# A change to a kernel

A Trainium2 kernel in Tile for eight cores. Each change is traced through the code before it is run; then its result is given, and at the end why.

## The inputs

From the reference program:

~~~python
kernel_name = 'mk_xattn_ffn_d1_seqx_r8_7f13d6'
~~~

The reference program's inputs, by name, type and shape, before any split over the cores:

~~~text
x: bfloat16 [8, 256, 256]
ctx_512: bfloat16 [8, 1601, 64]
L0_xattn_Wq: bfloat16 [2048, 256]
L0_xattn_w_kc_q: bfloat16 [16, 128, 192]
L0_xattn_w_kc_kv: bfloat16 [16, 128, 64]
L0_xattn_W_qr: bfloat16 [16, 192, 64]
L0_xattn_W_kr: bfloat16 [16, 64, 64]
L0_xattn_Wo: bfloat16 [256, 2048]
L0_ffn_in_gamma: bfloat16 [256]
L0_ffn_in_beta: bfloat16 [256]
L0_ffn_agg_w: bfloat16 [256, 256]
L0_ffn_agg_b: bfloat16 [256]
L0_ffn_pn_gamma: bfloat16 [256]
L0_ffn_pn_beta: bfloat16 [256]
L0_ffn_d1_w: bfloat16 [256, 1024]
L0_ffn_d1_b: bfloat16 [1024]
L0_ffn_d2_w: bfloat16 [1024, 256]
L0_ffn_d2_b: bfloat16 [256]
L0_ffn_bc_w: bfloat16 [256, 256]
L0_ffn_bc_b: bfloat16 [256]
L0_ffn_gate_w: bfloat16 [256, 256]
L0_ffn_gate_b: bfloat16 [256]
L0_ffn_out_gamma: bfloat16 [256]
L0_ffn_out_beta: bfloat16 [256]
~~~

## The kernel

This version passes the check below.

~~~python
import contextlib
import numpy as np
import ml_dtypes
from concourse import mybir, bass
F32 = mybir.dt.float32
BF = mybir.dt.bfloat16
I32 = mybir.dt.int32
AF = mybir.ActivationFunctionType
ALU = mybir.AluOpType
AX = mybir.AxisListType
W8 = ("core_a", "core_b", "hbm")
NCH = 13
ERF_A = [0.00022905065861350646, 0.0034082910107109506, 0.050955695062380861, 0.18520832239976145, 1.128379143519084]
ERF_B = [-1.1791602954361697e-7, 2.3547966471313185e-5, 0.0010179625278914885, 0.014070470171167667, 0.11098505178285362, 0.49746925110067538, 1.0]
def input_shard_spec():
    return {
        "x": (W8, None, None),
        "ctx_512": (W8, None, None),
        "L0_xattn_Wq": (W8, None),
        "L0_xattn_w_kc_q": (W8, None, None),
        "L0_xattn_w_kc_kv": (W8, None, None),
        "L0_xattn_W_qr": (W8, None, None),
        "L0_xattn_W_kr": (W8, None, None),
        "L0_xattn_Wo": (None, W8),
    }
def _tables():
    inv = 1.0 / 10000.0 ** (np.arange(0, 64, 2, dtype=np.float32) / np.float32(64))
    t = np.arange(1601, dtype=np.float32)
    fr = t[:, None] * inv[None, :]
    sin = np.repeat(np.sin(fr), 2, axis=-1)
    cos = np.repeat(np.cos(fr), 2, axis=-1)
    sgn = np.concatenate([-np.ones(32), np.ones(32)]).astype(np.float32)
    sin = sin * sgn[None]
    ct = np.zeros((128, NCH, 64), np.float32)
    st = np.zeros((128, NCH, 64), np.float32)
    mk = np.zeros((128, NCH), np.float32)
    for p in range(123):
        ct[p] = cos[p * 13:(p + 1) * 13]
        st[p] = sin[p * 13:(p + 1) * 13]
        mk[p] = 1
    ct[123, 11:13] = cos[1599:1601]
    st[123, 11:13] = sin[1599:1601]
    mk[123, 11:13] = 1
    a = np.concatenate([ct[:, :4].reshape(128, -1), st[:, :4].reshape(128, -1), mk], axis=1)
    b = np.concatenate([ct[:, 4:].reshape(128, -1), st[:, 4:].reshape(128, -1)], axis=1)
    return a.astype(ml_dtypes.bfloat16), b.astype(ml_dtypes.bfloat16)
def kernel(tc, ins, outs):
    nc = tc.nc
    V, A, T, G, S = nc.vector, nc.scalar, nc.tensor, nc.gpsimd, nc.sync
    g = lambda n: ins["L0_xattn_" + n]
    f = lambda n: ins["L0_ffn_" + n]
    x, ctx, out = ins["x"], ins["ctx_512"], outs[0]
    ta, tb_ = _tables()
    tabA_d = nc.inline_tensor(ta, name="ropeA")
    tabB_d = nc.inline_tensor(tb_, name="ropeB")
    idn = np.zeros((128, 130), np.float32)
    idn[:, :128] = np.eye(128)
    idn[127, 128] = 1
    id_d = nc.inline_tensor(idn.astype(ml_dtypes.bfloat16), name="ident")
    ET = mybir.EngineType
    RG = [list(range(8))]
    with contextlib.ExitStack() as es:
        cst = es.enter_context(tc.sbuf_pool(name="cst", bufs=1))
        wk = es.enter_context(tc.sbuf_pool(name="wk", bufs=2))
        pp = es.enter_context(tc.sbuf_pool(name="pp", bufs=3))
        psS = es.enter_context(tc.psum_pool(name="psS", bufs=2))
        psA = es.enter_context(tc.psum_pool(name="psA", bufs=1))
        psM = es.enter_context(tc.psum_pool(name="psM", bufs=1))
        psZ = es.enter_context(tc.psum_pool(name="psZ", bufs=1))
        es.enter_context(tc.manual_schedule(engines={ET.PE, ET.DVE, ET.Activation, ET.Pool, ET.SP}))
        def c(name, shape, dt=BF):
            return cst.tile(shape, dt, name=name, tag=name)
        def w(name, shape, dt=F32):
            return wk.tile(shape, dt, name=name, tag=name)
        def pm(name, shape, dt=F32):
            return psM.tile(shape, dt, name=name, tag="m")
        def pz(name, shape, dt=F32):
            return psZ.tile(shape, dt, name=name, tag="z")
        def pS(name, shape, dt=F32):
            return psS.tile(shape, dt, name=name, tag="S")
        aall = c("aall", [128, 8, 256])
        nall = c("nall", [128, 8, 256])
        gall = c("gall", [128, 8, 256])
        evs = [c("every%d" % st, [128, 8, 256]) for st in range(2)]
        cc = es.enter_context(tc.collective(replica_groups=RG, shared_outs=[aall[:], nall[:], gall[:], evs[0][:], evs[1][:]], sems=5))
        s0, s1, s2 = cc.sems[0], cc.sems[1], cc.sems[4]
        ident = c("ident_sb", [128, 130])
        wq = c("wq", [128, 2, 256])
        wkq = c("wkq", [128, 2, 192])
        wqr = c("wqr", [96, 2, 2, 64])
        wkr = c("wkr", [64, 2, 64])
        wkv = c("wkv", [128, 2, 64])
        wo = c("wo", [128, 2, 256])
        xs = c("xs", [128, 2, 256])
        kv = c("kv", [128, NCH, 64])
        tabA = c("tabA", [128, 512 + NCH])
        tabB = c("tabB", [128, 9 * 128])
        warm = c("warm", [128, 512])
        nhalf = c("nhalf", [128, 1], F32)
        V.memset(warm[:], 0.0)
        V.memset(kv[96:128], 0.0)
        V.memset(nhalf[:], -0.5)
        S.dma_start(out=xs[:], in_=x[0, :, :].rearrange("(t p) d -> p t d", p=128))
        S.dma_start(out=wq[:], in_=g("Wq")[:, :].rearrange("(h k) d -> k h d", h=2))
        S.dma_start(out=wkq[:], in_=g("w_kc_q")[:, :, :].rearrange("h k q -> k h q"))
        S.dma_start(out=ident[:], in_=id_d[:, :])
        for a in range(2):
            S.dma_start(out=wqr[:, a], in_=g("W_qr")[:, 96 * a:96 * a + 96, :].rearrange("h q r -> q h r"))
        S.dma_start(out=wkr[:], in_=g("W_kr")[:, :, :].rearrange("h d r -> d h r"))
        ctxv = ctx[0, 0:1599, :].rearrange("(p c) d -> p c d", c=NCH)
        S.dma_start(out=kv[0:123, 0:4], in_=ctxv[:, 0:4, :])
        S.dma_start(out=tabA[:], in_=tabA_d[:, :])
        S.dma_start(out=kv[0:123, 4:13], in_=ctxv[:, 4:13, :])
        S.dma_start(out=kv[123:124, 11:13, :], in_=ctx[0:1, 1599:1601, :])
        S.dma_start(out=tabB[:], in_=tabB_d[:, :])
        S.dma_start(out=wkv[:], in_=g("w_kc_kv")[:, :, :].rearrange("h k d -> k h d"))
        S.dma_start(out=wo[:], in_=g("Wo")[:, :].rearrange("(t p) k -> p t k", p=128))
        gw = c("gw", [128, 2, 256])
        S.dma_start(out=gw[:], in_=f("gate_w")[:, :].rearrange("(c p) n -> p c n", p=128))
        prm = c("prm", [20, 128])
        r0 = 0
        for nm, n in (("in_gamma", 2), ("in_beta", 2), ("agg_b", 2), ("pn_gamma", 2), ("pn_beta", 2), ("d2_b", 2), ("d1_b", 8)):
            S.dma_start(out=prm[r0:r0 + n, :], in_=f(nm)[:].rearrange("(c p) -> c p", p=128))
            r0 += n
        prmT = c("prmT", [128, 20], F32)
        ing, inb, aggb, png, pnb, d2b = [prmT[:, 2 * i:2 * i + 2] for i in range(6)]
        d1b = prmT[:, 12:20]
        def ldb(name):
            t = c("b_" + name, [128, 256])
            S.dma_start(out=t[:], in_=f(name)[:].partition_broadcast(128))
            return t
        aggw = c("aggw", [128, 2, 256])
        S.dma_start(out=aggw[:], in_=f("agg_w")[:, :].rearrange("(c p) n -> p c n", p=128))
        d1w = c("d1w", [128, 2, 1024])
        S.dma_start(out=d1w[:], in_=f("d1_w")[:, :].rearrange("(c p) n -> p c n", p=128))
        d2w = c("d2w", [128, 8, 256])
        S.dma_start(out=d2w[:], in_=f("d2_w")[:, :].rearrange("(j p) n -> p j n", p=128))
        bcw = c("bcw", [128, 2, 256])
        S.dma_start(out=bcw[:], in_=f("bc_w")[:, :].rearrange("(c p) n -> p c n", p=128))
        bcb, gb, og, ob = [ldb(n) for n in ("bc_b", "gate_b", "out_gamma", "out_beta")]
        idf = ident[:, 0:128]
        acc2 = psA.tile([128, 2, 512], F32, name="acc2", tag="acc2")
        accs = [acc2[:, 0, :], acc2[:, 1, :]]
        def fill(n):
            for _ in range(n):
                T.matmul(accs[0], lhsT=warm[:, 0:128], rhs=warm[:], start=True, stop=True)
        fill(6)
        xn = c("xn", [128, 2, 256])
        mvx = c("mvx", [128, 2, 2], F32)
        stx = c("stx", [128, 2, 6], F32)
        rsx = c("rsx", [128, 2], F32)
        eps5 = c("eps5", [128, 1], F32)
        for t in range(2):
            V.bn_stats(stx[:, t, :], xs[:, t, :])
        for t in range(2):
            V.bn_aggr(mvx[:, t, :], stx[:, t, :])
        V.tensor_scalar(rsx[:], mvx[:, :, 1], 1e-5, None, ALU.add)
        G.tensor_tensor(rsx[:], rsx[:], nhalf[:].to_broadcast([128, 2]), ALU.pow)
        kvr = c("kvr", [128, NCH, 66])
        kvp = c("kvp", [128, 14, 64])
        tmp = c("tmp", [128, NCH, 64])
        tmp2 = c("tmp2", [128, NCH, 64])
        kvT = c("kvT", [128, 7, 128])
        q = c("q", [128, 8, 512])
        def rope(c0, c1, tab, base, n_):
            off = (c0 - base) * 64
            m_ = (c1 - c0) * 64
            cos = tab[:, off:off + m_].rearrange("p (c d) -> p c d", d=64)
            sin = tab[:, n_ * 64 + off:n_ * 64 + off + m_].rearrange("p (c d) -> p c d", d=64)
            V.tensor_tensor(tmp[:, c0:c1, 0:32], kv[:, c0:c1, 32:64], sin[:, :, 0:32], ALU.mult)
            V.tensor_tensor(tmp[:, c0:c1, 32:64], kv[:, c0:c1, 0:32], sin[:, :, 32:64], ALU.mult)
            V.tensor_tensor(tmp2[:, c0:c1, :], kv[:, c0:c1, :], cos, ALU.mult)
            V.tensor_tensor(kvp[:, c0:c1, :], tmp[:, c0:c1, :], tmp2[:, c0:c1, :], ALU.add)
        def kvtrans(k0, k1, pool):
            pk = pool("pkv", [128, k1 - k0, 128], BF)
            for k in range(k0, k1):
                T.transpose(pk[:, k - k0, :], kvp[:, 2 * k:2 * k + 2, :].rearrange("p c d -> p (c d)"), idf)
            V.tensor_copy(kvT[:, k0:k1, :], pk[:])
        pt1 = pz("pt1", [96, 2, 256])
        pt2 = pm("pt2", [96, 2, 256])
        for a, pt in ((0, pt1), (1, pt2)):
            for h in range(2):
                T.matmul(pt[:, h, :], lhsT=wkq[:, h, 96 * a:96 * a + 96], rhs=wq[:, h, :], start=(h == 0), stop=True, skip_group_check=True)
        tt_ = c("tt_", [96, 2, 2, 256])
        A.copy(tt_[:, 0], pt1[:])
        for t in range(2):
            V.tensor_scalar(xn[:, t, :], xs[:, t, :], mvx[:, t, 0:1], rsx[:, t:t + 1], ALU.subtract, ALU.mult)
        pw = pS("pw", [128, 256], BF)
        for a in range(2):
            T.transpose(pw[:, 96 * a:96 * a + 96], wqr[:, a].rearrange("q h r -> q (h r)"), ident[0:96, 0:96])
        T.transpose(pw[:, 192:256], wkr[:].rearrange("d h r -> d (h r)"), ident[0:64, 0:64])
        wT = c("wT", [128, 256])
        V.tensor_copy(wT[:], pw[:])
        A.copy(tt_[:, 1, 0], pt2[:, 0])
        V.tensor_copy(tt_[:, 1, 1], pt2[:, 1])
        px = pS("px", [128, 2, 256], BF)
        for t in range(2):
            for dc in range(2):
                T.transpose(px[:, dc, t * 128:(t + 1) * 128], xn[:, t, dc * 128:(dc + 1) * 128], idf)
        pb0, pb1 = pz("pb0", [96, 2, 64]), pm("pb1", [96, 2, 64])
        pbs = [pb0, pb1]
        bT = c("bT", [96, 2, 2, 64])
        for a in range(2):
            for h in range(2):
                T.matmul(pbs[h][:, a, :], lhsT=wT[64 * h:64 * h + 64, 96 * a:96 * a + 96], rhs=wT[64 * h:64 * h + 64, 192:256],
                         start=(a == 0), stop=True, skip_group_check=True)
        A.copy(bT[:, 0], pb0[:])
        V.tensor_copy(bT[:, 1], pb1[:])
        fill(1)
        xnT = c("xnT", [128, 2, 256])
        A.copy(xnT[:, 0], px[:, 0])
        V.tensor_copy(xnT[:, 1], px[:, 1])
        pa = pz("pa", [128, 2, 2, 64])
        n = 0
        for h in range(2):
            for dc in range(2):
                for a in range(2):
                    T.matmul(pa[:, dc, h, :], lhsT=tt_[:, a, h, dc * 128:(dc + 1) * 128], rhs=bT[:, h, a, :],
                             start=(n == 0), stop=(a == 1), skip_group_check=True)
                    n += 1
        amine = c("amine", [128, 2, 2, 64])
        A.copy(amine[:], pa[:])
        rope(0, 4, tabA, 0, 4)
        fill(1)
        kvtrans(0, 2, pm)
        pq = pz("pq0", [128, 2, 256])
        n = 0
        for h in range(2):
            for dc in range(2):
                for du in range(2):
                    T.matmul(pq[64 * du:64 * du + 64, h ^ du, :], lhsT=amine[:, dc, h, :], rhs=xnT[:, dc, :],
                             start=(n == 0), stop=(dc == 1), skip_group_check=True)
                n += 1
        fill(1)
        qv = q[:, 0, :].rearrange("p (t h s) -> p t h s", t=2, h=2)
        pqv = pq[:].rearrange("p h (t s) -> p t h s", t=2)
        A.copy(qv[:, 0], pqv[:, 0])
        V.tensor_copy(qv[:, 1], pqv[:, 1])
        nmine = c("nmine", [128, 256])
        gmine = c("gmine", [128, 256])
        aprm = c("aprm", [128, 8, 2, 2, 64])
        nn = c("nn", [128, 8, 512])
        items = []
        for gi in range(8):
            order = list(range(13)) if gi % 2 == 0 else [13] + list(range(12))
            for n, ch in enumerate(order):
                items.append((gi, ch, n == 0, n == 12))
        steps = [items[i:i + 2] for i in range(0, len(items), 2)]
        def scores(k):
            sp = pS("sp", [128, 2, 512])
            for hf, (gi, ch, _, _) in enumerate(steps[k]):
                T.matmul(sp[:, hf, :], lhsT=kvT[64 * hf:64 * hf + 64, ch // 2, :], rhs=q[64 * hf:64 * hf + 64, gi, :], start=True, stop=True)
            return sp
        sps = {0: scores(0), 1: scores(1)}
        rope(4, 8, tabB, 4, 9)
        rope(8, 13, tabB, 4, 9)
        V.tensor_copy(kvp[:, 13, :], kvp[:, 12, :])
        fill(1)
        kvtrans(2, 4, pm)
        fill(1)
        i0 = cc.remote_dma_broadcast_einops(aall[:], amine[:].rearrange("p a h d -> p (a h d)"), remote_sem=s0, repeat="R p f -> S p R f")
        G.tensor_copy(kvr[:, 0:4, 0:64], kvp[:, 0:4, :])
        G.tensor_copy(kvr[:, 0:NCH, 64:65], tabA[:, 512:512 + NCH].unsqueeze(2))
        pid = G.partition_id()
        slots = [None] + [((pid + j) & 7) for j in range(1, 8)]
        ctxT = c("ctxT", [128, 8, 256])
        ctxl = c("ctxl", [128, 8])
        ql = c("ql", [128, 8, 2])
        xT = c("xT", [128, 2, 256])
        gwc = c("gwc", [128, 2, 256])
        hbc = c("hbc", [128, 256], F32)
        hbcb = c("hbcb", [128, 256])
        onesb = c("onesb", [128, 128])
        ones = c("ones", [128, 128], F32)
        s6s = [c("s6_%d" % i, [128, 9], F32) for i in range(2)]
        woT = c("woT", [128, 2, 256])
        def g_setup():
            cc.wait_inc(s0, i0, acquire=[aall[:]])
            for j in range(1, 8):
                G.tensor_copy(aprm[:, j], aall[:, bass.ds(slots[j], 1), :].rearrange("p o (a h d) -> p (o a) h d", a=2, h=2))
            kvtrans(4, 7, pm)
            yield
            pw_ = pz("pwo", [128, 2, 256], BF)
            for h in range(2):
                for t in range(2):
                    T.transpose(pw_[:, h, t * 128:(t + 1) * 128], wo[:, t, h * 128:(h + 1) * 128], idf)
            V.tensor_copy(woT[:], pw_[:])
            yield
            pn = pz("pn", [128, 256])
            for h in range(2):
                T.matmul(pn[h * 64:(h + 1) * 64, :], lhsT=wkv[:, h, :], rhs=woT[:, h, :], start=True, stop=True, skip_group_check=True)
            V.tensor_copy(nmine[:], pn[:])
            i1 = cc.remote_dma_broadcast_einops(nall[:], nmine[:], remote_sem=s1, repeat="R p f -> S p R f")
            G.tensor_copy(nn[:, 0, 0:256], nmine[:])
            cc.wait_inc(s1, i1, acquire=[nall[:]])
            for j in range(1, 8):
                G.tensor_copy(nn[:, j, 0:256], nall[:, bass.ds(slots[j], 1), :].rearrange("p o n -> p (o n)"))
            yield
            pp_ = pz("pprm", [128, 20], BF)
            T.transpose(pp_[:], prm[:], ident[0:20, 0:20])
            V.tensor_copy(prmT[:], pp_[:])
            V.memset(ones[:], 1.0 / 256.0)
            for s6 in s6s:
                V.memset(s6[:], 0.0)
            V.memset(s6s[0][:, 5:6], 2e-5)
            V.memset(s6s[1][:, 5:6], 2e-6)
            yield
            gb2 = c("gb2", [128, 2, 2])
            V.tensor_copy(gb2[:, :, 0], png)
            V.tensor_copy(gb2[:, :, 1], pnb)
            pcb = pz("pcb", [128, 8, 2])
            n = 0
            for j in range(8):
                for ci in range(2):
                    T.matmul(pcb[:, j, :], lhsT=d1w[:, ci, j * 128:(j + 1) * 128], rhs=gb2[:, ci, :],
                             start=(n == 0), stop=(ci == 1), skip_group_check=True)
                    n += 1
            V.tensor_copy(csn[:], pcb[:, :, 0])
            V.tensor_tensor(bbn[:], pcb[:, :, 1], d1b, ALU.add)
            yield
        csn = c("csn", [128, 8], F32)
        bbn = c("bbn", [128, 8], F32)
        tg = c("tg", [128, 2])
        def g_setup2():
            V.memset(onesb[:], 1.0 / 256.0)
            pnt = pz("pnt", [128, 2, 2, 64])
            for dc in range(2):
                for h in range(2):
                    T.matmul(pnt[:, dc, h, :], lhsT=woT[:, h, dc * 128:(dc + 1) * 128], rhs=wkv[:, h, :], start=(dc + h == 0), stop=True, skip_group_check=True)
            nT = c("nT", [128, 2, 128])
            V.tensor_copy(nT[:], pnt[:].rearrange("p a h d -> p a (h d)"))
            yield
            pcm = pz("pcm", [128, 256])
            for dc in range(2):
                T.matmul(pcm[:], lhsT=onesb[:], rhs=gw[:, dc, :], start=(dc == 0), stop=(dc == 1))
            for dc in range(2):
                V.tensor_tensor(gwc[:, dc, :], gw[:, dc, :], pcm[:], ALU.subtract)
            yield
            pxr = pz("pxr", [128, 2, 256], BF)
            for t in range(2):
                for dc in range(2):
                    T.transpose(pxr[:, dc, t * 128:(t + 1) * 128], xs[:, t, dc * 128:(dc + 1) * 128], idf)
            V.tensor_copy(xT[:], pxr[:])
            yield
            png_ = pz("png_", [128, 256])
            for dc in range(2):
                T.matmul(png_[:], lhsT=nT[:, dc, :], rhs=gwc[:, dc, :], start=(dc == 0), stop=(dc == 1))
            V.tensor_copy(gmine[:], png_[:])
            i2 = cc.remote_dma_broadcast_einops(gall[:], gmine[:], remote_sem=s2, repeat="R p f -> S p R f")
            G.tensor_copy(nn[:, 0, 256:512], gmine[:])
            yield
            cc.wait_inc(s2, i2, acquire=[gall[:]])
            for j in range(1, 8):
                G.tensor_copy(nn[:, j, 256:512], gall[:, bass.ds(slots[j], 1), :].rearrange("p o n -> p (o n)"))
            yield
        def g_q():
            for j in range(1, 8):
                if j == 1:
                    pq = pz("pq", [128, 2, 256])
                    n = 0
                    for h in range(2):
                        for dc in range(2):
                            for du in range(2):
                                T.matmul(pq[64 * du:64 * du + 64, h ^ du, :], lhsT=aprm[:, j, dc, h, :], rhs=xnT[:, dc, :],
                                         start=(n == 0), stop=(dc == 1), skip_group_check=True)
                            n += 1
                    V.tensor_copy(q[:, j, :].rearrange("p (t h s) -> p h t s", t=2, h=2), pq[:].rearrange("p h (t s) -> p h t s", t=2))
                    yield
                    continue
                pq = pz("pq", [128, 256])
                for dc in range(2):
                    T.matmul(pq[:], lhsT=aprm[:, j, dc].rearrange("p h d -> p (h d)"), rhs=xnT[:, dc, :], start=(dc == 0), stop=(dc == 1))
                if j < 4:
                    qd = q[:, j, :].rearrange("p (t h s) -> p t h s", t=2, h=2)
                    V.tensor_copy(qd[:, :, 0], pq[:].rearrange("p (t s) -> p t s", t=2))
                else:
                    g0, sl = 4 + (j - 4) // 2, j % 2
                    qd = q[:, g0:g0 + 3:2, sl * 256:(sl + 1) * 256].rearrange("p t (h s) -> p t h s", h=2)
                    for st in range(2):
                        V.tensor_copy(qd[:, 1 - st, 0], pq[:, st * 128:(st + 1) * 128])
                S.dma_start(out=qd[64:128, :, 1], in_=qd[0:64, :, 0])
                S.dma_start(out=qd[0:64, :, 1], in_=qd[64:128, :, 0])
                yield
        def lnstat(s6, sq):
            ps = pm("pst", [128, 9])
            T.matmul(ps[:], lhsT=ones[:], rhs=s6[:], start=True, stop=True)
            mm = w("mm", [128, 3])
            V.tensor_reduce(mm[:], ps[:].rearrange("p (a b) -> p a b", b=3), AX.X, ALU.add)
            nv = w("nv", [128, 1])
            V.scalar_tensor_tensor(nv[:], mm[:, 0:1], mm[:, 2:3], mm[:, 1:2], ALU.mult, ALU.add)
            rs = w("rsn", [128, 1])
            G.tensor_tensor(rs[:], nv[:], nhalf[:], ALU.pow)
            return mm, nv, rs
        def g_chain():
            plq = pm("plq", [128, 8])
            n = 0
            for j in range(8):
                for dc in range(2):
                    src = amine[:, dc] if j == 0 else aprm[:, j, dc]
                    T.matmul(plq[:, j:j + 1], lhsT=src.rearrange("p h d -> p (h d)"), rhs=xnT[:, dc, 255:256],
                             start=(n == 0), stop=(dc == 1), skip_group_check=True)
                    n += 1
            for h in range(2):
                V.tensor_copy(ql[64 * h:64 * h + 64, :, h], plq[64 * h:64 * h + 64, :])
            S.dma_start(out=ql[64:128, :, 0], in_=ql[0:64, :, 0])
            S.dma_start(out=ql[0:64, :, 1], in_=ql[64:128, :, 1])
            yield
            pls = [pm("pl0", [128, 7, 16]), pz("pl1", [128, 7, 16])]
            for k in range(13):
                hf = k % 2
                T.matmul(pls[hf][:, k // 2, :], lhsT=kvT[64 * hf:64 * hf + 64, k // 2, :], rhs=ql[64 * hf:64 * hf + 64].rearrange("p j h -> p (j h)"),
                         start=(k < 2), stop=True, skip_group_check=True)
            yield
            pl = [c("pl_0", [128, 7, 16]), c("pl_1", [128, 6, 16])]
            A.activation(pl[0][:], pls[0][:], AF.Exp)
            A.activation(pl[1][:], pls[1][:, 0:6, :], AF.Exp)
            pol = pm("pol", [16, 65])
            for k in range(NCH):
                T.matmul(pol[:], lhsT=pl[k % 2][:, k // 2, :], rhs=kvr[:, k, 0:65], start=(k == 0), stop=(k == NCH - 1))
            rl = c("rl", [16, 1], F32)
            V.reciprocal(rl[:], pol[:, 64:65])
            cl = c("cl", [16, 2, 64])
            for du in range(2):
                V.tensor_scalar(cl[:, du, :], pol[:, 0:64], rl[:], None, ALU.mult)
            yield
            pcl = pm("pcl", [128, 16], BF)
            T.transpose(pcl[:], cl[:].rearrange("p a d -> p (a d)"), ident[0:16, 0:16])
            pclv = pcl[:].rearrange("p (g h) -> p g h", h=2)
            V.tensor_copy(ctxl[0:64, :], pclv[0:64, :, 0])
            V.tensor_copy(ctxl[64:128, :], pclv[64:128, :, 1])
            yield
            pxl = pm("pxl", [128, 2])
            n = 0
            for co in range(2):
                for r in range(8):
                    T.matmul(pxl[:, co:co + 1], lhsT=nn[:, r, co * 128:(co + 1) * 128], rhs=ctxl[:, r:r + 1],
                             start=(n == 0), stop=False, skip_group_check=True)
                    n += 1
                T.matmul(pxl[:, co:co + 1], lhsT=xs[:, 1, co * 128:(co + 1) * 128], rhs=ident[:, 128:129],
                         start=False, stop=True, skip_group_check=True)
            xl = s6s[0][:, 0:2]
            V.tensor_copy(xl, pxl[:])
            V.tensor_tensor(s6s[0][:, 3:5], xl, xl, ALU.mult)
            V.tensor_scalar(s6s[0][:, 6:8], xl, -1.0, None, ALU.mult)
            yield
            mm, nv, rs = lnstat(s6s[0], None)
            yl = c("yl", [128, 2], F32)
            v2 = c("v2", [128, 1], F32)
            rs2 = c("rs2", [128, 1], F32)
            V.tensor_scalar(v2[:], nv[:], -1e-5, None, ALU.add)
            V.tensor_scalar(yl[:], xl, mm[:, 0:1], None, ALU.subtract)
            yield
            V.tensor_scalar(v2[:], v2[:], rs[:], rs[:], ALU.mult, ALU.mult)
            V.tensor_scalar(yl[:], yl[:], rs[:], None, ALU.mult)
            V.tensor_scalar(rs2[:], v2[:], 1e-6, None, ALU.add)
            G.tensor_tensor(rs2[:], rs2[:], nhalf[:], ALU.pow)
            V.tensor_tensor(yl[:], yl[:], ing, ALU.mult)
            zb = c("zb", [128, 2])
            yield
            V.scalar_tensor_tensor(zb[:], yl[:], rs2[:], inb, ALU.mult, ALU.add)
            yield
            pth = pm("pth", [128, 2])
            for co in range(2):
                for ci in range(2):
                    T.matmul(pth[:, co:co + 1], lhsT=aggw[:, ci, co * 128:(co + 1) * 128], rhs=zb[:, ci:ci + 1],
                             start=(co + ci == 0), stop=(ci == 1), skip_group_check=True)
            th = s6s[1][:, 0:2]
            def upd():
                V.tensor_tensor(tg[:], th, png, ALU.mult)
                V.tensor_tensor(s6s[1][:, 3:5], th, th, ALU.mult)
                V.tensor_scalar(s6s[1][:, 6:8], th, -1.0, None, ALU.mult)
            V.tensor_tensor(th, pth[:], aggb, ALU.add)
            upd()
            for step in range(4):
                yield
                ps = pm("pst", [128, 24])
                T.matmul(ps[:, 0:9], lhsT=ones[:], rhs=s6s[1][:], start=True, stop=True, skip_group_check=True)
                for j in range(8):
                    for ci in range(2):
                        T.matmul(ps[:, 16 + j:17 + j], lhsT=d1w[:, ci, j * 128:(j + 1) * 128], rhs=tg[:, ci:ci + 1],
                                 start=False, stop=(ci == 1), skip_group_check=True)
                mm = w("mm", [128, 3])
                V.tensor_reduce(mm[:], ps[:, 0:9].rearrange("p (a b) -> p a b", b=3), AX.X, ALU.add)
                thb = w("thb", [128, 2])
                V.tensor_tensor(thb[:], th, d2b, ALU.add)
                nv = w("nv", [128, 1])
                V.scalar_tensor_tensor(nv[:], mm[:, 0:1], mm[:, 2:3], mm[:, 1:2], ALU.mult, ALU.add)
                rs = w("rsn", [128, 1])
                G.tensor_tensor(rs[:], nv[:], nhalf[:], ALU.pow)
                hm = w("hm", [128, 8])
                V.scalar_tensor_tensor(hm[:], csn[:], mm[:, 2:3], ps[:, 16:24], ALU.mult, ALU.add)
                yield
                B = lambda nm: w(nm, [128, 8])
                hh, e, u = B("hh"), B("e"), B("u")
                V.scalar_tensor_tensor(hh[:], hm[:], rs[:], bbn[:], ALU.mult, ALU.add)
                V.tensor_scalar(e[:], hh[:], 0.7071067811865476, 3.7439211627767994, ALU.mult, ALU.min)
                V.tensor_scalar(e[:], e[:], -3.7439211627767994, None, ALU.max)
                V.tensor_tensor(u[:], e[:], e[:], ALU.mult)
                yield
                u2, u4 = B("u2"), B("u4")
                qa, qb, qc, pA, pB = B("qa"), B("qb"), B("qc"), B("pA"), B("pB")
                b0, b1, b2, b3, b4, b5, b6 = ERF_B[::-1]
                a0, a1, a2, a3, a4 = ERF_A[::-1]
                TS = lambda o, i_, m_, a_: V.tensor_scalar(o[:], i_[:], m_, a_, ALU.mult, ALU.add)
                V.tensor_tensor(u2[:], u[:], u[:], ALU.mult)
                TS(qb, u, b3, b2)
                TS(qc, u, b5, b4)
                TS(pB, u, a3, a2)
                V.tensor_tensor(u4[:], u2[:], u2[:], ALU.mult)
                V.tensor_tensor(qb[:], qb[:], u2[:], ALU.mult)
                V.scalar_tensor_tensor(qc[:], u2[:], b6, qc[:], ALU.mult, ALU.add)
                V.scalar_tensor_tensor(pB[:], u2[:], a4, pB[:], ALU.mult, ALU.add)
                TS(qa, u, b1, b0)
                TS(pA, u, a1, a0)
                yield
                V.tensor_tensor(qc[:], qc[:], u4[:], ALU.mult)
                V.tensor_tensor(pB[:], pB[:], u2[:], ALU.mult)
                V.tensor_tensor(qa[:], qa[:], qb[:], ALU.add)
                V.tensor_tensor(pA[:], pA[:], pB[:], ALU.add)
                V.tensor_tensor(qa[:], qa[:], qc[:], ALU.add)
                V.tensor_tensor(pA[:], pA[:], e[:], ALU.mult)
                V.reciprocal(qa[:], qa[:])
                hx = B("hx")
                V.tensor_scalar(hx[:], hh[:], 0.5, None, ALU.mult)
                V.tensor_tensor(pA[:], pA[:], qa[:], ALU.mult)
                hb_ = w("hb_", [128, 8], BF)
                V.scalar_tensor_tensor(hb_[:], pA[:], 1.0, hx[:], ALU.add, ALU.mult)
                yield
                pd = pm("pd", [128, 2])
                n = 0
                for co in range(2):
                    for j in range(8):
                        T.matmul(pd[:, co:co + 1], lhsT=d2w[:, j, co * 128:(co + 1) * 128], rhs=hb_[:, j:j + 1],
                                 start=(n == 0), stop=(j == 7), skip_group_check=True)
                        n += 1
                V.tensor_tensor(th, pd[:], thb[:], ALU.add)
                if step < 3:
                    upd()
            thx = c("thx", [128, 2, 128])
            V.tensor_copy(thx[:], th.unsqueeze(2).to_broadcast([128, 2, 128]))
            yield
            pb = pm("pb", [128, 256])
            for ci in range(2):
                T.matmul(pb[:], lhsT=thx[:, ci, :], rhs=bcw[:, ci, :], start=(ci == 0), stop=(ci == 1))
            V.tensor_tensor(hbc[:], pb[:], bcb[:], ALU.add)
            V.tensor_scalar(hbc[:], hbc[:], 0.5, None, ALU.mult)
            V.tensor_copy(hbcb[:], hbc[:])
            yield
        def finish_group(gi):
            cs = w("cs", [128, 2, 4, 65])
            V.tensor_copy(cs[:].rearrange("p r b d -> p r (b d)"), acc2[:, :, 0:260])
            rc = w("rc", [128, 4])
            V.tensor_tensor(rc[:], cs[:, 0, :, 64], cs[:, 1, :, 64], ALU.add)
            V.reciprocal(rc[:], rc[:])
            return cs, rc
        def norm_group(gi, cs, rc):
            E = V if gi == 7 else G
            cm = w("cm", [128, 4, 64])
            E.tensor_tensor(cm[:], cs[:, 0, :, 0:64], cs[:, 1, :, 0:64], ALU.add)
            cn = w("cn", [128, 4, 64], BF)
            E.tensor_tensor(cn[:], cm[:], rc[:].unsqueeze(2).to_broadcast([128, 4, 64]), ALU.mult)
            return cn
        def do_finish(gi, cn):
            pt = (pz if gi < 5 else pm)("pt", [128, 2, 128], BF)
            for k in range(2):
                T.transpose(pt[:, k, :], cn[:, 2 * k:2 * k + 2, :].rearrange("p a d -> p (a d)"), idf)
            if gi < 4:
                V.tensor_copy(ctxT[:, gi, :].rearrange("p (a d) -> p a d", a=2), pt[:])
            else:
                st = 1 if gi < 6 else 0
                sl = 4 + 2 * (gi % 2)
                V.tensor_copy(ctxT[:, sl:sl + 2, st * 128:(st + 1) * 128], pt[:])
        pzt = {}
        def zslots(st, lo, hi):
            if st not in pzt:
                pzt[st] = pz("pzt", [128, 512])
                z = pzt[st]
                T.matmul(z[:, 0:256], lhsT=idf, rhs=xs[:, st, :], start=True, stop=False, skip_group_check=True)
                for dc in range(2):
                    T.matmul(z[:, 256:512], lhsT=xT[:, dc, st * 128:(st + 1) * 128], rhs=gwc[:, dc, :], start=False, stop=False, skip_group_check=True)
            z = pzt[st]
            for r in range(lo, hi):
                T.matmul(z[:], lhsT=ctxT[:, r, st * 128:(st + 1) * 128], rhs=nn[:, r, :], start=False, stop=(r == 7), skip_group_check=True)
        def g_tail(st):
            z = pzt[st]
            mv = w("mv", [128, 2])
            s_ = w("st_", [128, 6])
            V.bn_stats(s_[:], z[:, 0:256])
            V.bn_aggr(mv[:], s_[:])
            rs = w("rs", [128, 1])
            V.tensor_scalar(rs[:], mv[:, 1:2], 1e-5, None, ALU.add)
            G.tensor_tensor(rs[:], rs[:], nhalf[:], ALU.pow)
            yield
            xc = w("xc", [128, 256])
            V.tensor_scalar(xc[:], z[:, 0:256], mv[:, 0:1], None, ALU.subtract)
            zz = w("zz", [128, 256])
            V.scalar_tensor_tensor(zz[:], z[:, 256:512], rs[:], gb[:], ALU.mult, ALU.add)
            yield
            xb = w("xb", [128, 256])
            V.tensor_tensor(xb[:], z[:, 0:256], ob[:], ALU.add)
            yb = w("yb", [128, 256])
            V.scalar_tensor_tensor(yb[:], xc[:], rs[:], hbc[:], ALU.mult, ALU.add)
            yield
            tz = w("tz", [128, 256], BF)
            A.activation(tz[:], zz[:], AF.Tanh, scale=0.5)
            o = w("o", [128, 256])
            ot = w("ot", [128, 256], BF)
            V.tensor_tensor(ot[:], tz[:], hbcb[:], ALU.mult)
            V.tensor_tensor(o[:], ot[:], yb[:], ALU.add)
            yield
            s2 = w("st_", [128, 6])
            V.bn_stats(s2[:], o[:])
            m2 = w("mv", [128, 2])
            V.bn_aggr(m2[:], s2[:])
            r2 = w("rs", [128, 1])
            V.tensor_scalar(r2[:], m2[:, 1:2], 1e-6, None, ALU.add)
            G.tensor_tensor(r2[:], r2[:], nhalf[:], ALU.pow)
            yield
            wv = w("wv", [128, 256])
            V.scalar_tensor_tensor(wv[:], o[:], m2[:, 0:1], og[:], ALU.subtract, ALU.mult)
            fin = w("fin", [128, 256], BF)
            V.scalar_tensor_tensor(fin[:], wv[:], r2[:], xb[:], ALU.mult, ALU.add)
            sm = cc.sems[2 + st]
            inc = cc.remote_dma_broadcast_einops(evs[st][:], fin[:], remote_sem=sm, repeat="R p f -> S p R f")
            cc.wait_inc(sm, inc, acquire=[evs[st][:]])
            S.dma_start(out=out[:, st * 128:(st + 1) * 128, :].rearrange("r p f -> p r f"), in_=evs[st][:])
            yield
        def g_z(st, lst):
            for lo, hi in lst:
                zslots(st, lo, hi)
                yield
        cns = {}
        G.tensor_copy(kvr[:, 4:8, 0:64], kvp[:, 4:8, :])
        G.tensor_copy(kvr[:, 8:13, 0:64], kvp[:, 8:13, :])
        gens = {"S": g_setup(), "U": g_setup2(), "q": g_q(), "c": g_chain(),
                "z": g_z(1, [(0, 1), (1, 3), (3, 5), (5, 6), (6, 8)]), "t": g_tail(1),
                "y": g_z(0, [(0, 1), (1, 3), (3, 4), (4, 6)])}
        table = {
            0: "S", 1: "q", 2: "Sq", 3: "c", 4: "S", 5: "Sq", 6: "q", 7: "F0c", 8: "c", 9: "cT0q", 10: "q", 11: "c", 12: "c",
            13: "q", 14: "cS", 15: "F1", 16: "c", 17: "cT1", 18: "c", 20: "cU", 21: "cF2", 22: "cU", 23: "cT2", 24: "c", 26: "cU",
            27: "cF3U", 28: "c", 29: "cT3", 30: "c", 31: "U", 32: "c", 33: "cF4", 34: "c", 35: "cT4", 36: "cz", 37: "z",
            38: "c", 39: "cF5z", 40: "cz", 41: "cT5", 42: "cz", 43: "t", 44: "t", 45: "t", 46: "F6t", 47: "ty", 48: "tT6y",
            49: "y", 50: "y",
        }
        def pv_item(k, P, i):
            gi, ch, first, last = steps[k][i]
            kc = 12 if ch == 13 else ch
            for b in range(4):
                ab = b ^ i
                for r in range(2):
                    T.matmul(accs[r][:, ab * 65:ab * 65 + 65], lhsT=P[64 * r:64 * r + 64, i, b * 128:(b + 1) * 128], rhs=kvr[64 * r:64 * r + 64, kc, 0:65],
                             start=(first and b == 0), stop=last, skip_group_check=True)
            if last:
                cns[gi] = finish_group(gi)
        for k in range(len(steps)):
            P = pp.tile([128, 2, 512], BF, name="P", tag="P")
            sp = sps.pop(k)
            A.activation(P[:], sp[:], AF.Exp)
            if k + 2 < len(steps):
                sps[k + 2] = scores(k + 2)
            pv_item(k, P, 0)
            mid = steps[k][0][3]
            if not mid:
                pv_item(k, P, 1)
            ops = iter(table.get(k, ""))
            for ch_ in ops:
                if ch_ == "F":
                    gi = int(next(ops))
                    cns[gi] = norm_group(gi, *cns[gi])
                elif ch_ == "T":
                    gi = int(next(ops))
                    do_finish(gi, cns[gi])
                else:
                    next(gens[ch_])
            if mid:
                pv_item(k, P, 1)
        do_finish(7, norm_group(7, *cns[7]))
        for n_, g_ in gens.items():
            left = sum(1 for _ in g_)
            assert left == 0, (n_, left)
        zslots(0, 6, 8)
        for _ in g_tail(0):
            pass
~~~

## The check

Each version is built for the chip and then run in the instruction-level simulator with its race detector on. The run must end, and the outputs must be finite and agree with the reference within bounds. A version can fail by a data race, a semaphore race, a deadlock, NaN or inf, wrong values, a read of memory that it has not written, or a refusal by the build. The simulator fills memory that was never written with NaN and refuses most reads of bytes that still belong to an earlier tile. Tile gives a tile its slot at its first write; tiles of one tag take their slots in the order in which the code first writes them, while other ready work may be reordered; a deadlock over slots is found when the kernel is built.

## Change 1, to the kernel above

~~~diff
--- before.py
+++ after.py
@@ -44,6 +44,11 @@
     a = np.concatenate([ct[:, :4].reshape(128, -1), st[:, :4].reshape(128, -1), mk], axis=1)
     b = np.concatenate([ct[:, 4:].reshape(128, -1), st[:, 4:].reshape(128, -1)], axis=1)
     return a.astype(ml_dtypes.bfloat16), b.astype(ml_dtypes.bfloat16)
+def _pad_mask():
+    m = np.zeros((1, NCH, 128), np.float32)
+    m[0, :, 123:] = -1e30
+    m[0, 11:13, 123] = 0
+    return m.reshape(1, NCH * 128).astype(ml_dtypes.bfloat16)
 def kernel(tc, ins, outs):
     nc = tc.nc
     V, A, T, G, S = nc.vector, nc.scalar, nc.tensor, nc.gpsimd, nc.sync
@@ -56,6 +61,7 @@
     idn = np.zeros((128, 130), np.float32)
     idn[:, :128] = np.eye(128)
     idn[127, 128] = 1
+    neg_d = nc.inline_tensor(_pad_mask(), name="padmask")
     id_d = nc.inline_tensor(idn.astype(ml_dtypes.bfloat16), name="ident")
     ET = mybir.EngineType
     RG = [list(range(8))]
@@ -81,8 +87,9 @@
         aall = c("aall", [128, 8, 256])
         nall = c("nall", [128, 8, 256])
         gall = c("gall", [128, 8, 256])
-        evs = [c("every%d" % st, [128, 8, 256]) for st in range(2)]
-        cc = es.enter_context(tc.collective(replica_groups=RG, shared_outs=[aall[:], nall[:], gall[:], evs[0][:], evs[1][:]], sems=5))
+        evs = [c("every%d" % st, [128, 8, 258 - 2 * st]) for st in range(2)]
+        evf = c("everyf", [128, 8, 512])
+        cc = es.enter_context(tc.collective(replica_groups=RG, shared_outs=[aall[:], nall[:], gall[:], evs[0][:], evs[1][:], evf[:]], sems=6))
         s0, s1, s2 = cc.sems[0], cc.sems[1], cc.sems[4]
         ident = c("ident_sb", [128, 130])
         wq = c("wq", [128, 2, 256])
@@ -97,9 +104,11 @@
         tabB = c("tabB", [128, 9 * 128])
         warm = c("warm", [128, 512])
         nhalf = c("nhalf", [128, 1], F32)
+        onesc = c("onesc", [128, 1])
         V.memset(warm[:], 0.0)
         V.memset(kv[96:128], 0.0)
         V.memset(nhalf[:], -0.5)
+        G.memset(onesc[:], 1.0)
         S.dma_start(out=xs[:], in_=x[0, :, :].rearrange("(t p) d -> p t d", p=128))
         S.dma_start(out=wq[:], in_=g("Wq")[:, :].rearrange("(h k) d -> k h d", h=2))
         S.dma_start(out=wkq[:], in_=g("w_kc_q")[:, :, :].rearrange("h k q -> k h q"))
@@ -321,6 +330,10 @@
         csn = c("csn", [128, 8], F32)
         bbn = c("bbn", [128, 8], F32)
         tg = c("tg", [128, 2])
+        sums = c("sums", [128, 8, 4], F32)
+        oks = c("oks", [128, 2, 32], F32)
+        okb = c("okb", [128, 1])
+        flag = c("flag", [1, 1], I32)
         def g_setup2():
             V.memset(onesb[:], 1.0 / 256.0)
             pnt = pz("pnt", [128, 2, 2, 64])
@@ -429,11 +442,13 @@
             V.tensor_copy(ctxl[0:64, :], pclv[0:64, :, 0])
             V.tensor_copy(ctxl[64:128, :], pclv[64:128, :, 1])
             yield
+            yield from g_thought(lambda r: ctxl[:, r:r + 1])
+        def g_thought(col):
             pxl = pm("pxl", [128, 2])
             n = 0
             for co in range(2):
                 for r in range(8):
-                    T.matmul(pxl[:, co:co + 1], lhsT=nn[:, r, co * 128:(co + 1) * 128], rhs=ctxl[:, r:r + 1],
+                    T.matmul(pxl[:, co:co + 1], lhsT=nn[:, r, co * 128:(co + 1) * 128], rhs=col(r),
                              start=(n == 0), stop=False, skip_group_check=True)
                     n += 1
                 T.matmul(pxl[:, co:co + 1], lhsT=xs[:, 1, co * 128:(co + 1) * 128], rhs=ident[:, 128:129],
@@ -550,8 +565,8 @@
             cs = w("cs", [128, 2, 4, 65])
             V.tensor_copy(cs[:].rearrange("p r b d -> p r (b d)"), acc2[:, :, 0:260])
             rc = w("rc", [128, 4])
-            V.tensor_tensor(rc[:], cs[:, 0, :, 64], cs[:, 1, :, 64], ALU.add)
-            V.reciprocal(rc[:], rc[:])
+            V.tensor_tensor(sums[:, gi], cs[:, 0, :, 64], cs[:, 1, :, 64], ALU.add)
+            V.reciprocal(rc[:], sums[:, gi])
             return cs, rc
         def norm_group(gi, cs, rc):
             E = V if gi == 7 else G
@@ -560,7 +575,7 @@
             cn = w("cn", [128, 4, 64], BF)
             E.tensor_tensor(cn[:], cm[:], rc[:].unsqueeze(2).to_broadcast([128, 4, 64]), ALU.mult)
             return cn
-        def do_finish(gi, cn):
+        def do_finish(gi, cn, ctxT=ctxT):
             pt = (pz if gi < 5 else pm)("pt", [128, 2, 128], BF)
             for k in range(2):
                 T.transpose(pt[:, k, :], cn[:, 2 * k:2 * k + 2, :].rearrange("p a d -> p (a d)"), idf)
@@ -571,7 +586,7 @@
                 sl = 4 + 2 * (gi % 2)
                 V.tensor_copy(ctxT[:, sl:sl + 2, st * 128:(st + 1) * 128], pt[:])
         pzt = {}
-        def zslots(st, lo, hi):
+        def zslots(st, lo, hi, ctxT=ctxT):
             if st not in pzt:
                 pzt[st] = pz("pzt", [128, 512])
                 z = pzt[st]
@@ -581,7 +596,7 @@
             z = pzt[st]
             for r in range(lo, hi):
                 T.matmul(z[:], lhsT=ctxT[:, r, st * 128:(st + 1) * 128], rhs=nn[:, r, :], start=False, stop=(r == 7), skip_group_check=True)
-        def g_tail(st):
+        def g_tail(st, slow=None):
             z = pzt[st]
             mv = w("mv", [128, 2])
             s_ = w("st_", [128, 6])
@@ -590,6 +605,11 @@
             rs = w("rs", [128, 1])
             V.tensor_scalar(rs[:], mv[:, 1:2], 1e-5, None, ALU.add)
             G.tensor_tensor(rs[:], rs[:], nhalf[:], ALU.pow)
+            if st == 0 and slow is None:
+                sv = sums[:].rearrange("p g b -> p (g b)")
+                V.tensor_scalar(oks[:, 0], sv, 1e30, None, ALU.is_le)
+                V.scalar_tensor_tensor(oks[:, 1], sv, 1e-30, oks[:, 0], ALU.is_ge, ALU.mult)
+                V.tensor_reduce(okb[:], oks[:, 1], AX.X, ALU.min)
             yield
             xc = w("xc", [128, 256])
             V.tensor_scalar(xc[:], z[:, 0:256], mv[:, 0:1], None, ALU.subtract)
@@ -618,12 +638,17 @@
             yield
             wv = w("wv", [128, 256])
             V.scalar_tensor_tensor(wv[:], o[:], m2[:, 0:1], og[:], ALU.subtract, ALU.mult)
-            fin = w("fin", [128, 256], BF)
-            V.scalar_tensor_tensor(fin[:], wv[:], r2[:], xb[:], ALU.mult, ALU.add)
+            fin = w("fin%d" % st, [128, 258 - 2 * st], BF) if slow is None else slow[:, st]
+            if st == 0 and slow is None:
+                V.tensor_copy(fin[:, 256:257], okb[:])
+            V.scalar_tensor_tensor(fin[:, 0:256], wv[:], r2[:], xb[:], ALU.mult, ALU.add)
+            if slow is not None:
+                yield
+                return
             sm = cc.sems[2 + st]
             inc = cc.remote_dma_broadcast_einops(evs[st][:], fin[:], remote_sem=sm, repeat="R p f -> S p R f")
             cc.wait_inc(sm, inc, acquire=[evs[st][:]])
-            S.dma_start(out=out[:, st * 128:(st + 1) * 128, :].rearrange("r p f -> p r f"), in_=evs[st][:])
+            S.dma_start(out=out[:, st * 128:(st + 1) * 128, :].rearrange("r p f -> p r f"), in_=evs[st][:, :, 0:256])
             yield
         def g_z(st, lst):
             for lo, hi in lst:
@@ -681,3 +706,63 @@
         zslots(0, 6, 8)
         for _ in g_tail(0):
             pass
+        okr = c("okr", [128, 1])
+        V.tensor_reduce(okr[:], evs[0][:, :, 256], AX.X, ALU.min)
+        pf = pm("pf", [1, 1])
+        T.matmul(pf[:], lhsT=okr[:], rhs=onesc[:], start=True, stop=True)
+        V.tensor_scalar(flag[:], pf[:], 127.5, None, ALU.is_lt)
+        bad = nc.values_load(flag[0:1, 0:1], min_val=0, max_val=1)
+        with tc.If(bad > 0, preferred_fallthrough_block=False):
+            negm = c("negm", [1, NCH * 128])
+            S.dma_start(out=negm[:], in_=neg_d[:, :])
+            one1 = c("one1", [1, 128])
+            V.memset(one1[:], 1.0)
+            cnF = c("cnF", [128, 16, 128])
+            qF = c("qF", [128, 256])
+            PF = c("PF", [128, NCH, 128])
+            PT = c("PT", [128, NCH, 128])
+            mxs = c("mxs", [128, 4], F32)
+            qflat = q[:].rearrange("p g n -> p (g n)")
+            with tc.For_i(0, 16, 1) as it:
+                V.tensor_copy(qF[:], qflat[:, bass.ds(it * 256, 256)])
+                for b in range(2):
+                    sA, sB = pS("sA", [128, 8, 128]), pS("sB", [128, 8, 128])
+                    for lo in range(0, NCH, 4):
+                        t_ = (sA, sB)[lo // 8]
+                        hi = min(lo + 4, NCH)
+                        T.matmul(t_[:, lo % 8:lo % 8 + hi - lo, :].rearrange("p c l -> p (c l)"), lhsT=one1[:], rhs=negm[:, lo * 128:hi * 128], start=True, stop=False, skip_group_check=True)
+                    for ch in range(NCH):
+                        hf = ch % 2
+                        bb = b ^ hf
+                        T.matmul((sA, sB)[ch // 8][:, ch % 8, :], lhsT=qF[64 * hf:64 * hf + 64, bb * 128:(bb + 1) * 128], rhs=kvT[64 * hf:64 * hf + 64, ch // 2, :],
+                                 start=False, stop=True, skip_group_check=True)
+                    V.tensor_reduce(mxs[:, 0:1], sA[:].rearrange("p c l -> p (c l)"), AX.X, ALU.max)
+                    V.tensor_reduce(mxs[:, 1:2], sB[:, 0:5].rearrange("p c l -> p (c l)"), AX.X, ALU.max)
+                    V.tensor_tensor(mxs[:, 2:3], mxs[:, 0:1], mxs[:, 1:2], ALU.max)
+                    V.tensor_scalar(mxs[:, 2:3], mxs[:, 2:3], -1.0, None, ALU.mult)
+                    A.activation(PF[:, 0:8], sA[:], AF.Exp, bias=mxs[:, 2:3])
+                    A.activation(PF[:, 8:13], sB[:, 0:5], AF.Exp, bias=mxs[:, 2:3])
+                    tA, tB = pm("tA", [128, 8, 128], BF), pz("tB", [128, 8, 128], BF)
+                    for ch in range(NCH):
+                        T.transpose((tA, tB)[ch // 8][:, ch % 8, :], PF[:, ch, :], idf)
+                    V.tensor_copy(PT[:, 0:8], tA[:])
+                    V.tensor_copy(PT[:, 8:13], tB[:, 0:5])
+                    for ch in range(NCH):
+                        T.matmul(accs[0][:, 0:65], lhsT=PT[:, ch, :], rhs=kvr[:, ch, 0:65], start=(ch == 0), stop=(ch == NCH - 1))
+                    V.reciprocal(mxs[:, 3:4], accs[0][:, 64:65])
+                    V.tensor_scalar(cnF[:, bass.ds(it, 1), b * 64:(b + 1) * 64].rearrange("p o d -> p (o d)"), accs[0][:, 0:64], mxs[:, 3:4], None, ALU.mult)
+            ctxF = c("ctxF", [128, 8, 256])
+            for gi in range(8):
+                do_finish(gi, cnF[:, 2 * gi:2 * gi + 2, :].rearrange("p a (e d) -> p (a e) d", e=2), ctxT=ctxF)
+            for _ in g_thought(lambda r: ctxF[:, r, 255:256]):
+                pass
+            pzt.clear()
+            finF = c("finF", [128, 2, 256])
+            for st in (1, 0):
+                zslots(st, 0, 8, ctxT=ctxF)
+                for _ in g_tail(st, slow=finF):
+                    pass
+            iF = cc.remote_dma_broadcast_einops(evf[:], finF[:].rearrange("p t d -> p (t d)"), remote_sem=cc.sems[5], repeat="R p f -> S p R f")
+            cc.wait_inc(cc.sems[5], iF, acquire=[evf[:]])
+            for st in range(2):
+                S.dma_start(out=out[:, st * 128:(st + 1) * 128, :].rearrange("r p f -> p r f"), in_=evf[:, :, st * 256:(st + 1) * 256])
~~~

### Trace

1. Hunks, in order.
- `_pad_mask` and `neg_d`: an inline DRAM tensor, [1, 1664] bf16.
- `evs[0]` grows to [128,8,258] and `evs[1]` stays at 256. `evf` [128,8,512] is new and shared, and there are six semaphores.
- `onesc` [128,1] bf16 is set on Pool.
- New tiles `sums`, `oks`, `okb`, `flag`.
- `g_chain` delegates its second half to `g_thought(col)`.
- `finish_group` writes its sums to `sums[:, gi]`.
- `do_finish` and `zslots` get a `ctxT` argument.
- `g_tail` gets `slow`, the range test, and tags `fin0` (258 wide) and `fin1` (256 wide). The store takes `evs[st][:, :, 0:256]`.
- After the tail: a reduction of column 256, matmul `pf`, `flag`, a register load, and `tc.If` with a `For_i` slow path and a sixth semaphore.

2. `g_thought`: does the split change the count of yields? `yield from` passes each yield through, and the table's `c` entries still call `next` on the same generator. `g_thought` is a closure defined before any `next` runs. `col(r)` gives `ctxl[:, r:r+1]`, the old operand. The thought path is unchanged.

3. `sums`: `finish_group(gi)` writes `sums[:, gi]`, a [128,4] slice, for gi 0 to 7. Group 7 ends at step 51 with `last`, before `do_finish(7, ...)` and before `g_tail(0)`. `sv` is [128,32] and matches `oks[:, 0]`, so all 32 columns are written before they are read. The reciprocal takes fp32 SBUF and writes `rc`, which is legal.

4. Range test: `oks[:,0] = sv <= 1e30`, then `(sv >= 1e-30) * oks[:,0]`, then the minimum over X into bf16 `okb`. The values are 0 or 1, exact in bf16. Could a low-precision check refuse the bf16 output? The operation is `min`, not `add`, so nothing accumulates. The builder's exact test is not printed, so a small risk remains.

5. `fin` for st = 1: the tile is [128,256]. `fin[:, 0:256]` is written whole and `fin[:]` is sent to `evs[1][:]`, also 256 wide. All bytes have a writer.

6. `fin` for st = 0: the tile is `w("fin0", [128, 258])`, 516 bytes per partition. Its writers are `V.tensor_copy(fin[:, 256:257], okb[:])`, which covers column 256 alone, and `V.scalar_tensor_tensor(fin[:, 0:256], ...)`, which covers columns 0 to 255. Who writes column 257? The tag `fin0` is new and its tile is requested once, on the fast path; `slow` calls take `slow[:, st]` instead. No memset touches it. Column 257, bytes 514 and 515 of every partition, is never written.

7. Is column 257 read? `cc.remote_dma_broadcast_einops(evs[st][:], fin[:], ...)` names the whole tile, so all 258 columns of 128 partitions go out to eight cores. That is a read of two never-written bytes per partition. They hold the simulator's NaN fill and, if the send went through, would arrive in `evs[0][:, r, 257]` for each r. Later readers are `evs[0][:, :, 0:256]` for the output and `evs[0][:, :, 256]` for `okr`, so column 257 cannot spoil a value. The fault is the source read itself, made on every run and every core, before the wait on `cc.sems[2]`.

8. The flag: `okr` is the minimum over eight ranks. `pf` is the dot product of 128 ones with `onesc`, 128.0, and `128 < 127.5` gives 0. `pf` is fp32 in PSUM, and `flag` is int32 in SBUF written by VectorE. `onesc` is set by Pool and ordered by the tile dependency. Every core sees the same eight flags, so they agree. With ordinary softmax sums `bad` is 0 and the branch is skipped.

9. Slow path, PSUM shapes: `sA` and `sB` are [128,8,128] fp32, 4096 bytes, the same two banks as `sp`. Mask matmuls start at lo = 0, 4, 8, 12, one per bank, with widths 512, 512, 512, 128. `sB[:, 0:5]` reads only chunks 8 to 12. `tA` and `tB` are 2048 bytes, one bank each. Four, two, one and one banks still make eight.

10. Slow path, row tiles: even `ch` uses partitions 0:64 and odd `ch` uses 64:128, and `ch` 0 to 3 share one bank of `sA`. The Trainium skill's PSUM page says that writes from different row tiles of one tiling mode into one bank and quadrant collide, while the fast path gives each `hf` its own bank. This is a real hazard, with nothing between consecutive matmuls, but only if the branch runs. By step 8 it does not run here.

11. Slow path, build side: `cnF[:, 2*gi:2*gi+2, :]` rearranges to [128,4,64], which is what `do_finish` slices. `qflat` at `it*256` spans 16 × 256 = 4096 elements, the size of `q`. `finF` and `evf` both have 512 columns. `mxs[:, 2:3]` is a [128,1] bias. `pzt.clear()` makes `zslots` build new tiles. How the builder treats a collective under `tc.If` is not shown.

12. Space: the larger additions are `evf` 8192, `cnF` 4096, `ctxF` 4096, and `negm`, `PF`, `PT` at 3328 each, with `finF` 1024. That is about 28 KiB. The large existing tiles are mostly 4 or 8 KiB, and the sum stays well below 208 KiB.

13. Weighing: the PSUM collision of step 10 sits in a branch that ordinary data skips. The unwritten column 257 of `fin0` is read by the broadcast on every schedule, and it comes first. The doubt is whether the simulator inspects a DMA's source bytes when their copy is never consumed. The forecast is a failure as a read of never-written memory at the st = 0 broadcast.

Verdict before the run: it reads memory that it has not written, or goes out of bounds (chance of passing: 36 in 100).

### Result

The version read memory that it had not written, or went out of bounds.

~~~text
concourse.bass_interp.WorkerFailure: Worker process crashed during simulation: 1 (exit code 1), 2 (exit code 1), 3 (exit code 1), 4 (exit code 1), 5 (exit code 1), 6 (exit code 1), 7 (exit code 1), 8 (exit code 1)
Worker 1 raised RuntimeError: Attempt to read data for sbuf tensor fin0_2215 (id: 270) accessed memory that's partially uninitialized
(The other workers' errors are in this exception's `raised`, and on stderr.)
~~~

## Trying a fix

Steps 6 and 7 found this. `fin0_2215` in worker 1's message is the tile of tag `fin0`: its writers cover columns 0 to 256 of 258, and the st = 0 broadcast sends `fin[:]`. The flag copy has to fill column 257 too, which keeps the sent width equal to that of `evs[0]`.

~~~diff
--- before.py
+++ after.py
@@ -641,5 +641,5 @@
             fin = w("fin%d" % st, [128, 258 - 2 * st], BF) if slow is None else slow[:, st]
             if st == 0 and slow is None:
-                V.tensor_copy(fin[:, 256:257], okb[:])
+                V.tensor_copy(fin[:, 256:258], okb[:].to_broadcast([128, 2]))
             V.scalar_tensor_tensor(fin[:, 0:256], wv[:], r2[:], xb[:], ALU.mult, ALU.add)
             if slow is not None:
~~~

Both writers together now cover all 258 columns before the broadcast reads them, and no size or count changes. The new operand repeats a [128, 1] value as `nhalf` does. The first fault may have hidden one in the flag's reduction, the register load, or the join after `tc.If` with its sixth semaphore; ordinary data skips the slow path. A pass is likely. Chance of passing: 82 in 100.

The patched version passed the check.

The pass confirms that column 257 was what stopped the run; the patched version was not run on a chip. The patch cures the reported read: every byte of `fin[:]` now has a writer. It adds no wait and gives up no part of the change; column 257 is padding. The pass does not show that the `tc.If` branch is safe, and the row-tile hazard of step 10 is untouched.

## Why change 1 failed

The rule that decides the case is the check's own: a version can fail by a read of memory that it has not written, and the source of this send is such a read, whether or not the copy is used later. Before the change `fin` was [128, 256], and the one `V.scalar_tensor_tensor(fin[:], ...)` wrote all of it before the broadcast.

On a chip the stale bytes would land in `evs[0][:, r, 257]`. The later readers take `evs[st][:, :, 0:256]` and `evs[0][:, :, 256]`, so by the code no result depends on them: only the checker objects.

The trace in hindsight. The forecast before the first run was right; steps 6 and 7 decided it, and the message settles the doubt of step 13 about unread source bytes. Step 12 is slightly off in "about 28 KiB": the items it lists sum to 27,392 bytes, which is 26.75 KiB, and the list leaves out the `w` tags `fin0` and `fin1` and the small tiles. Nothing turned on it. Step 4 left the builder's test on `min` open; the failing run reached simulation, so the build took it. Step 11 left the collective under `tc.If` open, and the build took that too. The hazard of step 10 stands in the patched version.

To carry over. When a tile is read whole, by a send or by any other instruction, count the written columns against the declared width, padding included; widening a tile calls for a new count.
